# A change to a kernel

A Trainium2 kernel in raw Bass. Each change is traced through the code before it is run; then its result is given, and at the end why.

## The inputs

From the reference program:

~~~python
kernel_name = 'mk_adaln_d1_jaxref_r8_563a82'
_drawn_inputs = setup_inputs
def setup_inputs(seed: int=0):
    np.random.seed(seed)
    _w = jnp.asarray
    def _L0_attn_setup():
        import jax, jax.numpy as jnp
        import numpy as np
        D_HEAD = 64
        MASK_FILL = -1000000.0
        key = jax.random.key(seed)
        ks = jax.random.split(key, 5)
        batch, seq, d_model, n_heads, d_head = (4, 256, 128, 16, D_HEAD)
        bound_qkv = float(np.sqrt(6.0 / (d_model + n_heads * d_head)))
        bound_out = float(np.sqrt(6.0 / (d_head + n_heads * d_model)))
        return {'resid': jax.random.normal(ks[0], (batch, seq, d_model), dtype=jnp.float32), 'W_Q': jax.random.uniform(ks[1], (d_model, n_heads, d_head), jnp.float32, -bound_qkv, bound_qkv), 'W_K': jax.random.uniform(ks[2], (d_model, n_heads, d_head), jnp.float32, -bound_qkv, bound_qkv), 'W_V': jax.random.uniform(ks[3], (d_model, n_heads, d_head), jnp.float32, -bound_qkv, bound_qkv), 'W_out': jax.random.uniform(ks[4], (d_head, n_heads, d_model), jnp.float32, -bound_out, bound_out), 'b_out': jnp.zeros((d_model,), dtype=jnp.float32)}
    _L0_attn_in = _L0_attn_setup()
    def _L0_ffn_setup():
        import jax, jax.numpy as jnp
        import numpy as np
        from jax import lax
        D = 128
        H = 512
        E = 8
        TOPK = 2
        key = jax.random.key(seed)
        ks = jax.random.split(key, 7)
        s = 0.02
        return {'x': jax.random.normal(ks[0], (2, 256, D), dtype=jnp.float32), 'W1': jax.random.normal(ks[1], (E, D, H), dtype=jnp.float32) * s, 'b1': jnp.zeros((E, H), dtype=jnp.float32), 'W2': jax.random.normal(ks[2], (E, H, D), dtype=jnp.float32) * s, 'b2': jnp.zeros((E, D), dtype=jnp.float32), 'Wr': jax.random.normal(ks[3], (D, E), dtype=jnp.float32) * s, 'br': jnp.zeros((E,), dtype=jnp.float32)}
    _L0_ffn_in = _L0_ffn_setup()
    _L0_c = _w((lambda *s: np.random.randn(*s).astype(np.float32) * 0.05)(16, 128))
    _L0_wmod = _w((lambda *s: np.random.randn(*s).astype(np.float32) * 0.05)(128, 6 * 128) * 128 ** (-0.5))
    _d = {'L0_attn_resid': _L0_attn_in['resid'], 'L0_attn_W_Q': _L0_attn_in['W_Q'], 'L0_attn_W_K': _L0_attn_in['W_K'], 'L0_attn_W_V': _L0_attn_in['W_V'], 'L0_attn_W_out': _L0_attn_in['W_out'], 'L0_attn_b_out': _L0_attn_in['b_out'], 'L0_ffn_W1': _L0_ffn_in['W1'], 'L0_ffn_b1': _L0_ffn_in['b1'], 'L0_ffn_W2': _L0_ffn_in['W2'], 'L0_ffn_b2': _L0_ffn_in['b2'], 'L0_ffn_Wr': _L0_ffn_in['Wr'], 'L0_ffn_br': _L0_ffn_in['br'], 'L0_c': _L0_c, 'L0_wmod': _L0_wmod}
    _x0 = _d['L0_attn_resid']
    _d['L0_attn_resid'] = jax.random.normal(jax.random.fold_in(jax.random.key(seed), 1), (16, 512, 128), dtype=_x0.dtype)
    del _x0
    return _d
def setup_inputs(seed=0):
    import zlib
    import numpy as np
    out = dict(_drawn_inputs(seed))
    spreads = {'L0_attn_b_out': (0.0, 0.338),
     'L0_ffn_b1': (0.0, 0.8),
     'L0_ffn_b2': (0.0, 0.487),
     'L0_ffn_br': (0.0, 0.46)}
    factors = {'L0_attn_W_Q': 8.0,
     'L0_attn_W_K': 8.0,
     'L0_attn_W_V': 4.134,
     'L0_attn_W_out': 4.081,
     'L0_ffn_W1': 5.97,
     'L0_ffn_W2': 5.39,
     'L0_ffn_Wr': 3.655}
    for name, (base, spread) in spreads.items():
        noise = np.random.default_rng([zlib.crc32(name.encode()), seed]).standard_normal(out[name].shape)
        drawn = base * np.exp(spread * noise) if base else spread * noise
        out[name] = jnp.asarray(drawn.astype(out[name].dtype))
    for name, factor in factors.items():
        out[name] = (out[name] * factor).astype(out[name].dtype)
    return out
~~~

## The kernel

This version passes the check below. Parts that the changes do not touch are left out, as marked.

~~~python
from contextlib import ExitStack
import concourse.bass as bass
from concourse import mybir
F32 = mybir.dt.float32
F32R = mybir.dt.float32r
ALU = mybir.AluOpType
ACT = mybir.ActivationFunctionType
AX = mybir.AxisListType
ds = bass.ds
P = 128
EPS = 1e-5
NEG = -1e30
# ... lines 13 to 20 left out
V_CHUNKS_FIRST = [[], [0, 1, 2, 3], [4], [5], [6], [7], [], [8]]
def chunks(p, first, last):
    now = (V_CHUNKS_FIRST if first else V_CHUNKS)[p]
    return [] if last and p == 7 else now
# ... lines 25 to 31 stand in the diff
def ahead_before(e):
    return sum(len(AHEAD[i]) for i in range(e))
def adaln_moe_kernel(nc, resid, W_Q, W_K, W_V, W_out, b_out, W1, b1, W2, b2, Wr, br, c_in, wmod, out):
    B, S, D = resid.shape
    NH, DH = W_Q.shape[1], W_Q.shape[2]
    E, _, H = W1.shape
    NT = S // P
    NP = NH // 2
    HC = H // P
    QK = NH * DH
    SCALE = float(DH) ** -0.5
    assert D == P and S == 512 and DH == 64 and NP == 8 and E == 8 and HC == 4 and B >= 4
    with ExitStack() as ctx:
        def sb(name, shape, dt=F32, at=ctx):
            return at.enter_context(nc.sbuf_tensor(name, shape, dt))
        def sem(name):
            return ctx.enter_context(nc.semaphore(name))
        banks = ctx.enter_context(nc.psum_tensor("banks", [P, 8, 512], F32))
        z_bank, q_bank, k_bank = banks[:, 0, :], banks[:, 1, :], banks[:, 2, :]
        s_banks = [banks[:, 2 + i, :] for i in range(4)]
        o_bank, spare, g_bank = banks[:, 3, :], banks[:, 6, :], banks[:, 7, :]
        V_BANK = [spare, o_bank]
        S_BANK = [s_banks[0:2], s_banks[2:4], [spare, g_bank]]
        T_PAIR, T_PAIR_END = [6, 0, 4], [0, 4, 6]
        T_PLACE = [2, 3, 1]
        x_all = sb("x_all", [P, B * NT, D])
        ident = sb("ident", [P, P])
        mod_cols = sb("mod_cols", [P, 6, B])
# ... lines 60 to 70 left out
        xn = sb("xn", [P, NT, D])
        hf = sb("hf", [P, S])
        def pair(per, b, p):
            return per * NP * b + per * p
        def wait_alone(engine, semaphore, count):
            engine.wait_ge(semaphore, count)
            engine.nop(nofuse=True)
# ... lines 78 to 102 left out
        def turned(u, first_bank):
            two = banks[:, first_bank:first_bank + 2, :]
            if u < 2:
                return (probs_T[:, u, 0:1024].rearrange("p (j a s) -> p j a s", a=2, s=DH),
# ... lines 107 to 112 stand in the diff
            return before(*before(b, p))
        def three_before(b, p):
            return before(*two_before(b, p))
        def after(b, p):
            return (b, p + 1) if p < NP - 1 else (b + 1, 0)
        x_in = sem("x_in")
        with ExitStack() as pa:
# ... lines 120 to 130 left out
            attn_T = sa("attn_T", [P, S])
# ... lines 132 to 137 left out
        with ExitStack() as pb:
# ... lines 139 to 191 left out
            Y_LAST = [banks[:, 5, 0:2 * P], banks[:, 0, 0:2 * P]]
            hT_bank, wT_bank, out_bank = banks[:, 6, :], banks[:, 6, :], banks[:, 7, :]
# ... lines 194 to 212 left out
            r_stat, r_mv, r_eps, r_rstd, r_xn = (sem(f"r_{n}") for n in ("stat", "mv", "eps", "rstd", "xn"))
            r_T_ps, r_full, r_hi, r_lo = (sem(f"r_{n}") for n in ("T_ps", "full", "hi", "lo"))
# ... lines 215 to 249 left out
            z_ps = sem("z_ps")
            v_ps = sem("v_ps")
            lnT_ps = sem("lnT_ps")
            o_ps = sem("o_ps")
            oT_ps = sem("oT_ps")
# ... lines 255 to 261 left out
            o_half = sem("o_half")
# ... lines 263 to 265 left out
            t_dve = sem("t_dve")
            s_masked = sem("s_masked")
# ... lines 268 to 271 left out
            ln_xn = sem("ln_xn")
            h_rest = sem("h_rest")
            o_gated = sem("o_gated")
            x_mid = sem("x_mid")
# ... lines 276 to 278 left out
            with nc.Block() as block:
                @block.sync
                def _(sp):
# ... lines 282 to 329 left out
                    for half in range(2):
                        sp.wait_ge(y_out, B + half)
                        sp.dma_start(out[B - 1, half * 2 * P:(half + 1) * 2 * P].rearrange("(t p) d -> p t d", p=P),
                                     y_result[:, 2 * half:2 * half + 2, :]).then_inc(stored, 16)
                    sp.wait_ge(stored, 16 * (B + 1))
                @block.gpsimd
                def _(pool):
# ... lines 337 to 342 left out
                    pool.memset(ident[:, :], 0.0).then_inc(pool_zero, 1)
# ... lines 344 to 354 left out
                    for half in range(2):
                        pool.dma_start(raw_wo[half * DH:(half + 1) * DH, :].rearrange("p (n d) -> p n d", n=NP),
                                       wo_v[half]).then_inc(load_w[3], 16)
# ... lines 358 to 361 left out
                    def router_inv_std(b):
                        wait_alone(pool, r_mv, NT * b + NT)
                        pool.tensor_scalar(var_eps[:, :], meanvar[:, :, 1], EPS, 1.0, ALU.add, ALU.mult).then_inc(r_eps, 1)
# ... lines 365 to 368 left out
                    def add_expert(b, e):
# ... lines 370 to 372 left out
                        pool.tensor_tensor(acc[:, :], acc[:, :], y_w[:, :], ALU.add).then_inc(y_summed, 1)
                    def body(b, first, last):
                        for p in range(NP):
# ... lines 376 to 379 left out
                            wait_alone(pool, rden, pair(1, b, p) + 1)
# ... lines 381 to 388 left out
                    def experts(b, first, last):
# ... lines 390 to 393 left out
                        if first:
                            pool.wait_ge(oT_ps, B)
# ... lines 396 to 399 left out
                def _(pe):
# ... lines 401 to 405 left out
                    def project_q(b, p):
                        pe.wait_ge(h_rest, b + 1)
                        if not isinstance(b, int) or b > 0 or p > 0:
                            pe.wait_ge(q_lo, pair(1, b, p))
                        cols = slice(p * P, (p + 1) * P)
                        split_product(q_bank, (wq[0][:, cols], wq[1][:, cols]), h_cols).then_inc(qk_ps, 1)
                    def project_k(b, p):
                        if not isinstance(b, int) or b > 0 or p > 0:
# ... lines 414 to 424 stand in the diff
                            pe.wait_ge(k_lo, pair(1, b, p) + 1)
                        if young and not begin:
                            pe.wait_ge(s_masked, (2, 6, 8)[u])
                        if not young and u > 0:
                            pe.wait_ge(t_dve, pair(2, b, p) - (3, 2)[u - 1])
                        for r in UNITS[u]:
                            n = (r + 1) * P
                            at = ROW_IN_BANK[r]
                            rows = slice(r * P, (r + 1) * P)
                            for q, k, start, stop in ((q_hi2, k_hi2, True, False), (q_lo2, k_hi2, False, False),
                                                      (q_hi2, k_lo2, False, True)):
                                for h in range(2):
                                    own = slice(h * DH, (h + 1) * DH)
                                    mm = pe.matmul(S_BANK[u][h][:, at:at + n], q[own, p % 2, rows],
                                                   k[own, p % 2, 0:n], start=start, stop=stop)
                        mm.then_inc(s_ps, 1)
                    T_HEAD = [(0, r) for r in range(4)] + [(1, r) for r in range(1, 4)] + [(3, 3)]
                    T_UNITS = [[(h, c, r, j * DH) for j, (c, r) in enumerate(T_HEAD)] for h in range(2)]
                    T_UNITS.append([(h, 2, r, (2 * h + r - 2) * DH) for h in range(2) for r in (2, 3)])
                    def transposes(b, p, u, first_bank):
                        for h, c, r, at in T_UNITS[u]:
                            src = ROW_AT[r] + c * P
                            for half in range(2):
                                own = slice(half * DH, (half + 1) * DH)
                                mm = pe.transpose(banks[:, first_bank + half, at:at + DH],
                                                  probs[own, p % 2, h, src:src + P], ident[own, own])
                        mm.then_inc(t_ps, 1)
                    def weigh_values(b, p, bank=z_bank):
                        pe.wait_ge(t_dve, pair(2, b, p) + 2)
                        pe.wait_ge(t_act, pair(1, b, p) + 1)
                        pe.wait_ge(v_done, 8 * b + 4 + 4 * (p // 4))
                        for c in range(NT):
                            for h in range(2):
                                n = S - c * P
                                hc = (2 * p + h) * DH
                                mm = pe.matmul(bank[h * DH:(h + 1) * DH, c * P:S], v_sb[:, c, hc:hc + DH],
                                               probs_T[:, h, KEY_AT[c]:KEY_AT[c] + n], start=(c == 0), stop=(c == NT - 1))
                        mm.then_inc(z_ps, 1)
                    def values(b, p, n, i):
                        t, half = i % 4, (i // 4) % 2
                        if i == 8:
                            pe.wait_ge(h_rest, b + 2)
                        pe.wait_ge(s_masked, pair(8, b, p) + (7, 2)[n])
                        toks, cols = slice(t * P, (t + 1) * P), slice(half * 512, half * 512 + 512)
                        split_product(V_BANK[n], (h_hi[:, toks], h_lo[:, toks]),
                                      (wv[0][:, cols], wv[1][:, cols])).then_inc(v_ps, 1)
                    def project_out(b, half, masked, part=range(4), bank=o_bank):
                        pe.wait_ge(z_done, pair(1, b, 4 * half + 4))
                        pe.wait_ge(s_masked, masked)
                        for i in part:
                            p, begin, end = 4 * half + i, i == 0, i == 3
                            pe.matmul(bank, wo[0][:, p, :], z_hi[:, p, :], start=begin, stop=False)
                            pe.matmul(bank, wo[1][:, p, :], z_hi[:, p, :], start=False, stop=False)
# ... lines 478 to 490 stand in the diff
                            mm = pe.transpose(bank[:, t * P:(t + 1) * P], xn[:, t, :], ident[:, :])
                        mm.then_inc(r_T_ps, 1)
                    def router_products(b):
                        pe.wait_ge(r_full, b + 1)
                        for t in range(NT):
                            mm = pe.matmul(logit_T_bank[32 * t:32 * t + E, :], wr_sb[:, :], hf[:, t * P:(t + 1) * P],
                                           start=True, stop=True)
                        mm.then_inc(logit_T_ps, 1)
                    def router_turn(b):
                        pe.wait_ge(logit_T_ok, b)
                        pe.transpose(banks[:, 7, P:2 * P], logits_T[:, :], ident[:, :]).then_inc(r_logit_ps, 1)
                    def router_logits(b, bank):
                        pe.wait_ge(r_full, b + 1)
                        for t in range(NT):
                            mm = pe.matmul(bank[:, t * E:(t + 1) * E], hf[:, t * P:(t + 1) * P],
                                           wr_sb[:, :], start=True, stop=True)
                        mm.then_inc(r_logit_ps, 1)
                    def weights_T(b, bank=wT_bank):
                        pe.wait_ge(r_w, b + 1)
                        pe.transpose(bank[0:NT * E, 0:P], w_now[:, :, :].rearrange("p t e -> p (t e)"), ident[:, :])\
                            .then_inc(r_wT_ps, 1)
                    def first_chunk(b, e, c, begin):
                        if not begin:
                            pe.wait_ge(hid, HC * expert(b, e - 1) + c + 1)
                        cols = slice(c * P, (c + 1) * P)
                        pe.matmul(banks[:, c, :], w1_hi[:, e, cols], h_hi[:, :], start=True, stop=False)
                        pe.matmul(banks[:, c, :], w1_lo[:, e, cols], h_hi[:, :], start=False, stop=False)
                        pe.matmul(banks[:, c, :], w1_hi[:, e, cols], h_lo[:, :], start=False, stop=True)\
# ... lines 519 to 524 left out
                    def second_layer(b, e, young):
                        y_bank = y_banks[e % 2]
                        if not young:
                            pe.wait_ge(y_weighted, expert(b, e) - 1)
                        for c in range(HC):
# ... lines 530 to 533 left out
                            mm = pe.matmul(y_bank, w2_hi[:, e, c, :], lo, start=False, stop=(c == HC - 1))
                        mm.then_inc(y_ps, 1)
                    def sum_T(b):
                        pe.wait_ge(y_gated, b + 1)
                        for t in range(NT):
                            mm = pe.transpose(out_bank[:, t * P:(t + 1) * P], acc_gated[:, t * P:(t + 1) * P],
                                              ident[:, :])
                        mm.then_inc(out_ps, 1)
                    def body(b, first, last):
                        for p in range(NP):
                            begin, young = first and p == 0, first and p < 2
                            has_next = not (last and p == NP - 1)
                            prev, prev2, nxt = before(b, p), two_before(b, p), after(b, p)
                            done = pair(8, b, p)
                            now = chunks(p, first, last)
                            put = chunk_banks(p, first, last)
                            if p > 0 and 1 in chunk_banks(p - 1, first, last):
                                pe.wait_ge(v_done, 8 * b + chunks(p - 1, first, last)[-1] + 1)
                            if p == 0 and not first:
# ... lines 553 to 567 stand in the diff
                            scores(b, p, 2, begin, young)
                            if not young:
                                weigh_values(*prev2)
                            if begin:
# ... lines 572 to 574 left out
                            if begin:
                                pe.wait_ge(w_split, 2)
                            if has_next:
                                pe.wait_ge(s_masked, done + 1)
# ... lines 579 to 582 left out
                                pe.wait_ge(w_split, 4)
                            for n, i in enumerate(now):
                                if n > 1:
                                    pe.wait_ge(v_done, 8 * b + now[n - 2] + 1)
# ... lines 587 to 600 stand in the diff
                                pe.wait_ge(s_masked, done + 1)
                                router_logits(0, k_bank)
                                project_out(b, 0, done + 2, range(2))
                            if not begin:
# ... lines 605 to 610 stand in the diff
                                transposes(*prev, 0, T_PAIR[0])
                                if not young:
                                    pe.wait_ge(z_done, pair(1, *prev))
                                if has_next:
                                    pe.wait_ge(q_lo, pair(1, *nxt) + 1)
                                pe.nop(nofuse=True)
                                transposes(*prev, 1, T_PAIR[1])
                    def keep_busy(n):
                        for _ in range(n):
                            pe.matmul(spare[:, 0:P], ident[:, :], mask_w[:, 384:512], start=True, stop=True)
                    pe.wait_ge(pool_const, 3)
                    pe.wait_ge(load_c, 16)
                    pe.transpose(g_bank[:, 0:B], c_rows, ident[0:B, 0:B]).then_inc(c_ps, 1)
                    def modulation(bank, js):
                        for j in js:
                            mm = pe.matmul(bank[:, j * B:(j + 1) * B], wmod_sb[:, j * D:(j + 1) * D], silu_c,
                                           start=True, stop=True)
                        mm.then_inc(mod_ps, 1)
# ... lines 629 to 631 left out
                    modulation(s_banks[0], (0, 1))
                    modulation(s_banks[1], (2, 3))
                    for t in range(NT):
                        pe.wait_ge(ln_xn, t + 1)
                        mm = pe.transpose(s_banks[3][:, t * P:(t + 1) * P], xn[:, t, :], ident[:, :])
                    mm.then_inc(lnT_ps, 1)
                    modulation(s_banks[1], (4, 5))
# ... lines 639 to 651 left out
                    pe.transpose(g_bank[:, 64:64 + E], b2_rows, ident[0:E, 0:E]).then_inc(b_ps, 1)
                    keep_busy(8)
                    end = B - 1
# ... lines 655 to 663 left out
                    wait_alone(pe, p_norm, pair(8, end, NP))
# ... lines 665 to 667 left out
                    wait_alone(pe, z_done, pair(1, end, NP - 1))
                    transposes(end, NP - 1, 1, T_PAIR_END[1])
                    pe.wait_ge(o_half, B)
                    first_chunk(0, 0, 3, True)
                    weigh_values(end, NP - 1, banks[:, 6, :])
                    weights_T(0, s_banks[2])
# ... lines 674 to 676 left out
                    project_out(end, 1, pair(8, end, NP), bank=s_banks[3])
                    first_chunk(0, 1, 2, False)
                    first_chunk(0, 1, 3, False)
                    def experts(b, first, last):
                        for e in range(E):
# ... lines 682 to 685 left out
                            if first and e == 4:
                                norm_T(b + 1)
# ... lines 688 to 691 left out
                            if first and e == 2:
                                pe.wait_ge(x_mid, B)
                            if first and e > 0:
                                wait_split(pe, 2, e - 1)
                            if e > 0:
                                second_layer(b, e - 1, first and e < 3)
# ... lines 698 to 704 stand in the diff
                                norm_T(b + 1)
                            if not first and not last and e == 4:
                                pe.wait_ge(y_out, b)
                                router_products(b + 1)
# ... lines 709 to 716 left out
                    for half in range(2):
                        cols = slice(half * 2 * P, (half + 1) * 2 * P)
                        for c in range(HC):
                            if half == 0:
                                pe.wait_ge(hid_lo_ok, HC * expert(B - 1, E - 1) + c + 1)
                            hi, lo = hid_hi[:, (E - 1) % 2, c, cols], hid_lo[:, (E - 1) % 2, c, cols]
                            pe.matmul(Y_LAST[half], w2_hi[:, E - 1, c, :], hi, start=(c == 0), stop=False)
                            pe.matmul(Y_LAST[half], w2_lo[:, E - 1, c, :], hi, start=False, stop=False)
                            mm = pe.matmul(Y_LAST[half], w2_hi[:, E - 1, c, :], lo, start=False, stop=(c == HC - 1))
                        mm.then_inc(y_ps, 1)
                    for t in range(NT):
                        if t % 2 == 0:
                            pe.wait_ge(half_gated, t // 2 + 2)
                        mm = pe.transpose(banks[:, 6 + t // 2, t % 2 * P:(t % 2 + 1) * P], acc_gated[:, t * P:(t + 1) * P],
                                          ident[:, :])
                        if t % 2 == 1:
# ... lines 733 to 743 stand in the diff
                        if reused:
                            act.wait_ge(s_ps, pair(3, b, p) - 3)
                        act.activation(q_hi2[:, p % 2, :], q_bank, ACT.Copy).then_inc(q_hi, 1)
                    def round_k(b, p):
                        act.wait_ge(qk_ps, pair(2, b, p) + 2)
                        act.activation(k_hi2[:, p % 2, :], k_bank, ACT.Copy).then_inc(k_hi, 1)
                    def evac_T(b, p, begin, first_bank=T_PAIR[1]):
                        act.wait_ge(t_ps, pair(3, b, p) + T_PLACE[1])
                        if not begin:
                            act.wait_ge(z_ps, pair(1, b, p))
                        act.activation(*turned(1, first_bank), ACT.Copy).then_inc(t_act, 1)
                    def exponentials(b, p, h, u, rows=None):
                        for i, r in enumerate(UNITS[u]):
                            if rows is not None and r not in rows:
                                continue
                            at, n, col = ROW_AT[r], (r + 1) * P, 4 * h + r
                            act.wait_ge(s_masked, pair(8, b, p) + masked_at(h, u) + i + 1)
                            part = probs[:, p % 2, h, at:at + n]
                            act.activation(part, part, ACT.Exp, bias=neg_max[:, p % 2, col:col + 1], scale=-1.0,
                                           accum_out=denom[:, p % 2, col:col + 1]).then_inc(p_exp, 1)
                    def round_h(b):
                        act.wait_ge(h_full, b + 1)
                        if not isinstance(b, int) or b > 0:
                            act.wait_ge(qk_ps, pair(2, b, 0))
                        act.activation(h_hi[:, :], hf[:, :], ACT.Copy).then_inc(h_rounded, 1)
                    def round_z(b, p, bank=z_bank):
                        act.wait_ge(z_ps, pair(1, b, p) + 1)
                        act.activation(z_hi[:, p, :], bank, ACT.Copy).then_inc(z_rounded, 1)
                    def half_out(b):
                        act.wait_ge(o_ps, 2 * b + 1)
                        if not isinstance(b, int) or b > 0:
                            act.wait_ge(o_gated, b)
                        act.activation(o_part[:, :], o_bank, ACT.Identity, bias=bo_gated[:, ds(b, 1)],
                                       scale=gate_cols[:, 0, ds(b, 1)]).then_inc(o_half, 1)
                    def values_out(b, n, i):
                        cols = slice((i // 4) % 2 * 512, (i // 4) % 2 * 512 + 512)
                        act.wait_ge(v_ps, 8 * b + i + 1)
                        act.activation(v_sb[:, i % 4, cols], V_BANK[n], ACT.Copy).then_inc(v_done, 1)
                    def round_weights(i):
                        (hi, lo), raw, load = flat_w[i], (raw_w + [raw_wo])[i], load_w[i]
                        begin = P if i < 2 else 0
                        act.wait_ge(load, 32 if i == 3 else 16)
                        act.activation(hi[:, begin:QK], raw[:, begin:QK], ACT.Copy).then_inc(w_rounded, 1)
                    def round_first(i):
                        (hi, lo), raw = flat_w[i], raw_w[i]
                        act.wait_ge(load_first[i], 16)
                        act.activation(hi[:, 0:P], raw[:, 0:P], ACT.Copy).then_inc(first_rounded, 1)
                    act.wait_ge(c_ok, 1)
                    act.activation(e_c, c_cols, ACT.Exp, scale=-1.0).then_inc(exp_c, 1)
# ... lines 793 to 812 stand in the diff
                        act.activation(logits_T[:, :], logit_T_bank, ACT.Copy).then_inc(logit_T_ok, 1)
                    def logit_exp(b):
                        act.wait_ge(r_shift, b + 1)
                        act.activation(expd[:, :, :], shifted[:, :, :], ACT.Exp).then_inc(r_exp, 1)
                    def router_round_h(b):
# ... lines 818 to 822 left out
                        act.activation(h_hi[:, :], hf[:, :], ACT.Copy).then_inc(r_hi, 1)
                    def weights_out(b, bank=wT_bank):
# ... lines 825 to 827 left out
                        act.activation(w_T[:, :], bank[0:NT * E, 0:P], ACT.Copy).then_inc(r_wT, 1)
                    def gate_sum(b):
# ... lines 830 to 832 left out
                        act.activation(acc_gated[:, :], acc[:, :], ACT.Identity,
                                       scale=gate_cols[:, 1, ds(b, 1)]).then_inc(y_gated, 1)
# ... lines 835 to 837 left out
                    def hidden_chunk(b, e, c, young):
                        act.wait_ge(hid_ps, HC * expert(b, e) + c + 1)
                        if not young:
                            act.wait_ge(hid_lo_ok, HC * expert(b, e - 2) + c + 1)
                        act.activation(hidden[:, e % 2, c, :], banks[:, c, :], ACT.Gelu,
                                       bias=b1_cols[:, e * HC + c:e * HC + c + 1]).then_inc(hid, 1)
# ... lines 844 to 853 left out
                    def front(b, p, first, last):
                        begin = first and p == 0
                        has_next = not (last and p == NP - 1)
                        prev, nxt = before(b, p), after(b, p)
# ... lines 858 to 860 left out
                        if begin:
# ... lines 862 to 867 left out
                        if has_next and not begin:
                            round_q(*nxt, True)
                        exponentials(b, p, 1, 1, [0])
                        if has_next and not begin:
# ... lines 872 to 879 left out
                    def rear(b, p, first, last):
                        begin = first and p == 0
                        prev = before(b, p)
                        now = chunks(p, first, last)
                        put = chunk_banks(p, first, last)
# ... lines 885 to 893 stand in the diff
                        if p == 6 and last:
                            router_round_h(0)
                        exponentials(b, p, 1, 2)
                        if not begin:
                            evac_T(*prev, first and p == 1)
                        if begin:
# ... lines 900 to 906 left out
                    round_z(B - 1, NP - 2, banks[:, 4, :])
# ... lines 908 to 911 left out
                    evac_T(B - 1, NP - 1, False, T_PAIR_END[1])
                    hidden_chunk(0, 0, 2, True)
                    round_w(1, 7)
                    round_z(B - 1, NP - 1, banks[:, 6, :])
                    weights_out(0, s_banks[2])
# ... lines 917 to 921 left out
                    def experts(b, first, last):
                        for e in range(E):
                            young = first and e < 2
# ... lines 925 to 961 left out
                def _(dve):
# ... lines 963 to 970 left out
                    def ln_apply(b, tiles=range(NT)):
                        dve.wait_ge(ln_rstd, b + 1)
                        if not isinstance(b, int) or b > 0:
                            dve.wait_ge(lnT_ps, b)
                        for t in tiles:
                            dve.tensor_scalar(xn[:, t, :], x_all[:, ds(b * NT + t, 1), :].rearrange("p a d -> p (a d)"),
                                              meanvar[:, t, 0:1], rstd[:, t:t + 1], ALU.subtract, ALU.mult)\
                                .then_inc(ln_xn, 1)
                    def rest_h(b):
                        dve.wait_ge(h_rounded, b + 1)
                        dve.tensor_tensor(h_lo[:, :], hf[:, :], h_hi[:, :].bitcast(F32), ALU.subtract).then_inc(h_rest, 1)
                    def rest_q(b, p):
                        dve.wait_ge(q_hi, pair(1, b, p) + 1)
                        dve.tensor_tensor(q_lo2[:, p % 2, :], q_bank, q_hi2[:, p % 2, :].bitcast(F32),
                                          ALU.subtract).then_inc(q_lo, 1)
                    def rest_k(b, p):
                        dve.wait_ge(k_hi, pair(1, b, p) + 1)
                        dve.tensor_tensor(k_lo2[:, p % 2, :], k_bank, k_hi2[:, p % 2, :].bitcast(F32),
                                          ALU.subtract).then_inc(k_lo, 1)
                    def evac_T(b, p, u, begin, first_bank):
                        dve.wait_ge(t_ps, pair(3, b, p) + T_PLACE[u])
                        if not begin:
                            dve.wait_ge(z_ps, pair(1, b, p))
                        dve.tensor_copy(*turned(u, first_bank)).then_inc(t_dve, 1)
                    def mask_and_max(b, p, h, u):
                        wait_alone(dve, s_ps, pair(3, b, p) + u + 1)
                        for r in UNITS[u]:
                            at, n, col = ROW_AT[r], (r + 1) * P, ROW_IN_BANK[r]
                            dve.tensor_tensor_reduce(out=probs[:, p % 2, h, at:at + n],
                                                     in0=S_BANK[u][h][:, col:col + n],
                                                     in1=mask_w[:, 512 - n:512], scale=-SCALE, scalar=BIG,
                                                     op0=ALU.add, op1=ALU.min,
                                                     accum_out=neg_max[:, p % 2, 4 * h + r:4 * h + r + 1])\
                                .then_inc(s_masked, 1)
                    def invert_sums(b, p):
                        dve.wait_ge(p_exp, pair(8, b, p) + 8)
                        dve.reciprocal(rdenom[:, p % 2, :], denom[:, p % 2, :]).then_inc(rden, 1)
                    def rest_z(b, p, bank=z_bank):
                        dve.wait_ge(z_rounded, pair(1, b, p) + 1)
                        dve.tensor_tensor(z_lo[:, p, :], bank, z_hi[:, p, :].bitcast(F32), ALU.subtract)\
                            .then_inc(z_done, 1)
                    def gate_attention(b, bank=o_bank):
                        dve.wait_ge(o_ps, 2 * b + 2)
                        dve.wait_ge(o_half, b + 1)
                        if not isinstance(b, int) or b > 0:
# ... lines 1016 to 1026 stand in the diff
                        ins.then_inc(dve_chain, 1)
                        dve.wait_ge(dve_chain, done[0])
                    def link_alone(ins):
                        done[0] += 1
                        ins.then_inc(dve_chain, 1)
                        wait_alone(dve, dve_chain, done[0])
                    def split_weights(i):
                        (hi, lo), raw = flat_w[i], (raw_w + [raw_wo])[i]
                        begin = P if i < 2 else 0
                        dve.wait_ge(w_rounded, i + 1)
                        dve.tensor_tensor(lo[:, begin:QK], raw[:, begin:QK], hi[:, begin:QK].bitcast(F32), ALU.subtract)\
# ... lines 1038 to 1043 left out
                    def gate(g):
                        raw, sign, mag = mod_cols[:, (2, 5)[g], :], g_sign[g], g_mag[g]
# ... lines 1046 to 1064 left out
                    dve.tensor_scalar(mod_cols[:, 1, :], mod_cols[:, 1, :], 1.0, None, ALU.add).then_inc(mod_ok, 1)
# ... lines 1066 to 1085 left out
                    def norm_stats(b):
                        links[0] = 0
                        if isinstance(b, int) and b == 0:
                            dve.wait_ge(x_mid, 1)
# ... lines 1090 to 1094 left out
                    def norm_rows(b, tiles=range(NT)):
                        dve.wait_ge(r_rstd, b + 1)
                        if isinstance(b, int) and b == 0:
                            dve.wait_ge(lnT_ps, B)
                        for t in tiles:
                            dve.tensor_scalar(xn[:, t, :], tile_of(x_all, b, t), meanvar[:, t, 0:1], rstd[:, t:t + 1],
                                              ALU.subtract, ALU.mult).then_inc(r_xn, 1)
# ... lines 1102 to 1127 left out
                    def rest_chunk(b, e, c, young):
                        hi, full = hid_hi[:, e % 2, c, :], hidden[:, e % 2, c, :]
# ... lines 1130 to 1134 left out
                        else:
                            own_before = 2 * expert(b, e) - ahead_before(e if in_first else E)
                            own = [i for i in (2, 3) if not (in_first and i in AHEAD[e])].index(c) + 1
                            dve.wait_ge(hid, HC * expert(b, e) + c + 1)
                            if not young:
                                dve.wait_ge(y_ps, expert(b, e - 1))
                            dve.tensor_copy(hi, full).then_inc(hid_hi_dve, 1)
                            dve.wait_ge(hid_hi_dve, own_before + own)
                        dve.tensor_tensor(hid_lo[:, e % 2, c, :], full, hi.bitcast(F32), ALU.subtract)\
                            .then_inc(hid_lo_ok, 1)
                    def weigh_expert(b, e, begin):
                        dve.wait_ge(y_ps, expert(b, e) + 1)
                        dve.wait_ge(w_laid[e], 16 * (b + 1))
                        if e == 0 and not begin:
# ... lines 1149 to 1151 left out
                        dve.scalar_tensor_tensor(out=acc[:, :] if e == 0 else y_w[:, :], in0=y_banks[e % 2],
                                                 scalar=b2_cols[:, e:e + 1], in1=w_rows[:, e, :],
                                                 op0=ALU.add, op1=ALU.mult).then_inc(y_weighted, 1)
                    def finish(b, begin):
                        dve.wait_ge(out_ps, b + 1)
                        if not begin:
                            dve.wait_ge(stored, 16 * b)
                        dve.tensor_tensor(y_result[:, :, :], out_bank.rearrange("p (t d) -> p t d", t=NT),
# ... lines 1160 to 1169 stand in the diff
                            rest_k(*nxt)
                        mask_and_max(b, p, 1, 1)
                        mask_and_max(b, p, 0, 2)
                        mask_and_max(b, p, 1, 2)
                    def rear(b, p, first, last):
                        begin, early = first and p == 0, first and p < 2
                        prev, nxt = before(b, p), after(b, p)
# ... lines 1177 to 1187 left out
                        if has_next and not begin:
# ... lines 1189 to 1198 left out
                            router_rest_h(0)
                        if first and p in (2, 5):
                            gate(p // 3)
                        if first and p == 5:
# ... lines 1203 to 1212 stand in the diff
                    invert_sums(end, NP - 1)
                    choose(0, k_bank[:, 0:NT * E].rearrange("p (t e) -> p t e", t=NT))
                    split_expert(1, 2)
                    rest_z(end, NP - 2, banks[:, 4, :])
                    split_expert(1, 3)
                    evac_T(end, NP - 1, 2, False, T_PAIR_END[2])
                    evac_T(end, NP - 1, 0, False, T_PAIR_END[0])
# ... lines 1220 to 1222 left out
                    rest_z(end, NP - 1, banks[:, 6, :])
# ... lines 1224 to 1227 left out
                    gate_attention(end, s_banks[3])
                    def experts(b, first, last):
                        for e in range(E):
                            young = first and e < 2
# ... lines 1232 to 1235 left out
                            for c in range(HC):
                                if e == 7 and c == 1 and not first and not last:
                                    router_rest_h(b + 1)
                                if first and e == 1 and c == 2:
                                    add_attention(end, s_banks[3])
                                if not (first and e == 0):
                                    rest_chunk(b, e, c, young)
# ... lines 1243 to 1259 left out
                    dve.scalar_tensor_tensor(out=acc_gated[:, :], in0=y_w[:, :], scalar=gate_cols[:, 1, B - 1:B],
                                             in1=acc_gated[:, :], op0=ALU.mult, op1=ALU.add).then_inc(half_gated, 1)
                    dve.wait_ge(w_laid[E - 1], 16 * B)
                    dve.wait_ge(half_gated, 1)
                    for half in range(2):
                        cols = slice(half * 2 * P, (half + 1) * 2 * P)
                        dve.wait_ge(y_ps, expert(B - 1, E - 1) + half + 1)
                        dve.scalar_tensor_tensor(out=acc[:, cols], in0=Y_LAST[half],
                                                 scalar=b2_cols[:, E - 1:E], in1=w_rows[:, E - 1, cols],
                                                 op0=ALU.add, op1=ALU.mult).then_inc(half_weighed, 1)
                        dve.wait_ge(half_weighed, half + 1)
                        dve.scalar_tensor_tensor(out=acc_gated[:, cols], in0=acc[:, cols], scalar=gate_cols[:, 1, B - 1:B],
                                                 in1=acc_gated[:, cols], op0=ALU.mult, op1=ALU.add).then_inc(half_gated, 1)
                    dve.wait_ge(stored, 16 * (B - 1))
                    for half in range(2):
                        dve.wait_ge(out_ps, B + half)
# ... lines 1276 to 1297 left out
~~~

## The check

Each version is built for the chip and then run in the instruction-level simulator with its race detector on. The run must end, and the outputs must be finite and agree with the reference within bounds. A version can fail by a data race, a semaphore race, a deadlock, NaN or inf, wrong values, a read of memory that it has not written, or a refusal by the build. The simulator fills memory that was never written with NaN and refuses most reads of bytes that still belong to an earlier tile.

## Change 1, to the kernel above

~~~diff
--- before.py
+++ after.py
@@ -25,7 +25,7 @@
 KEY_AT = {0: 0, 1: 512, 3: 896, 2: 1024}
 def chunk_banks(p, first, last):
     n = len(chunks(p, first, last))
-    return [1] if n == 1 and p not in (4, 5) else [i % 2 for i in range(n)]
+    return [1] if n == 1 else [i % 2 for i in range(n)]
 def masked_at(h, u):
     return (h, 2 + 2 * h, 6 + h)[u]
 AHEAD = [[], [2, 3], [2, 3], [2, 3], [2, 3], [2], [], [2]]
@@ -107,6 +107,9 @@
                         two.rearrange("p a (j s) -> p j a s", s=DH))
             return (probs_T[:, :, 1024:1280].rearrange("p h (r a s) -> p h r a s", a=2, s=DH),
                     two[:, :, 0:256].rearrange("p a (h r s) -> p h r a s", h=2, s=DH))
+        side = banks[:, 4:6, 256:512].rearrange("p a (t s) -> p t a s", s=DH)
+        def in_halves(x):
+            return x.rearrange("p (t a s) -> p t a s", a=2, s=DH)
         def before(b, p):
             return (b, p - 1) if p > 0 else (b - 1, NP - 1)
         def two_before(b, p):
@@ -414,11 +417,15 @@
                             pe.wait_ge(k_lo, pair(1, b, p))
                         cols = slice(p * P, (p + 1) * P)
                         split_product(k_bank, (wk[0][:, cols], wk[1][:, cols]), h_cols).then_inc(qk_ps, 1)
+                    def turn_beside(tiles):
+                        for t, tile in enumerate(tiles):
+                            for half in range(2):
+                                own = slice(half * DH, (half + 1) * DH)
+                                mm = pe.transpose(side[:, t, half, :], tile[own, :], ident[own, own])
+                        return mm
                     def h_transposes(b):
-                        pe.wait_ge(ln_xn, NT * b + NT)
-                        for t in range(NT):
-                            mm = pe.transpose(o_bank[:, t * P:(t + 1) * P], xn[:, t, :], ident[:, :])
-                        mm.then_inc(lnT_ps, 1)
+                        wait_alone(pe, ln_xn, NT * b + NT)
+                        turn_beside([xn[:, t, :] for t in range(NT)]).then_inc(lnT_ps, 1)
                     def scores(b, p, u, begin, young):
                         if u == 0:
                             pe.wait_ge(q_lo, pair(1, b, p) + 1)
@@ -478,13 +485,17 @@
                             mm = pe.matmul(bank, wo[0][:, p, :], z_lo[:, p, :], start=False, stop=end)
                         if end:
                             mm.then_inc(o_ps, 1)
-                    def attention_T(b, masked, bank=o_bank):
+                    def attention_T_beside(b):
+                        wait_alone(pe, o_gated, b + 1)
+                        turn_beside([attn_T[:, t * P:(t + 1) * P] for t in range(NT)]).then_inc(oT_ps, 1)
+                    def attention_T(b, bank):
                         pe.wait_ge(o_gated, b + 1)
-                        if masked is not None:
-                            pe.wait_ge(s_masked, masked)
                         for t in range(NT):
                             mm = pe.transpose(bank[:, t * P:(t + 1) * P], attn_T[:, t * P:(t + 1) * P], ident[:, :])
                         mm.then_inc(oT_ps, 1)
+                    def norm_T_beside(b):
+                        wait_alone(pe, r_xn, NT * b + NT)
+                        turn_beside([xn[:, t, :] for t in range(NT)]).then_inc(r_T_ps, 1)
                     def norm_T(b, bank=hT_bank):
                         pe.wait_ge(r_xn, NT * b + NT)
                         for t in range(NT):
@@ -553,15 +564,15 @@
                                 pe.wait_ge(v_done, 8 * b + 1)
                             if p == 3 and not first:
                                 pe.wait_ge(o_gated, b)
+                            if p == 7 and not last:
+                                pe.wait_ge(o_half, b + 1)
+                            scores(b, p, 0, begin, young)
                             if p == 5 and not first:
                                 pe.wait_ge(x_mid, b)
                             if p == 6 and not last:
                                 pe.wait_ge(h_full, b + 2)
                             if p == 6 and last:
                                 pe.wait_ge(r_full, 1)
-                            if p == 7 and not last:
-                                pe.wait_ge(o_half, b + 1)
-                            scores(b, p, 0, begin, young)
                             scores(b, p, 1, begin, young)
                             if begin:
                                 pe.wait_ge(b_ok, 1)
@@ -587,14 +598,6 @@
                                 values(b, p, put[n], i)
                             if p == 2 and not first:
                                 project_out(b - 1, 1, done + 2)
-                            if p == 4 and not first:
-                                attention_T(b - 1, done + 2)
-                            if p == 5 and not last:
-                                pe.wait_ge(s_masked, done + 2)
-                                h_transposes(b + 1)
-                            if p == 5 and last:
-                                pe.wait_ge(s_masked, done + 2)
-                                norm_T(0, o_bank)
                             if p == 6 and not last:
                                 project_out(b, 0, done + 2)
                             if p == 7 and last:
@@ -605,6 +608,12 @@
                                 pe.wait_ge(s_masked, done + 6)
                                 wait_alone(pe, p_norm, pair(8, *prev) + 8)
                                 transposes(*prev, 2, T_PAIR[2])
+                                if p == 4 and not first:
+                                    attention_T_beside(b - 1)
+                                if p == 5 and not last:
+                                    h_transposes(b + 1)
+                                if p == 5 and last:
+                                    norm_T_beside(0)
                                 if 0 in put:
                                     pe.wait_ge(v_done, 8 * b + now[len(put) - 1 - put[::-1].index(0)] + 1)
                                 wait_alone(pe, s_masked, done + 8)
@@ -698,7 +707,7 @@
                             elif not first:
                                 second_layer(b - 1, E - 1, False)
                             if first and e == 1:
-                                attention_T(end, None, s_banks[3])
+                                attention_T(end, s_banks[3])
                             if not first and e == 3:
                                 sum_T(b - 1)
                             if not first and not last and e == 3:
@@ -733,11 +742,11 @@
                             mm.then_inc(out_ps, 1)
                 @block.scalar
                 def _(act):
-                    def h_evac(b, bank=o_bank):
+                    def h_evac(b, full, turned_h):
                         act.wait_ge(lnT_ps, b + 1)
                         if not isinstance(b, int) or b > 0:
                             act.wait_ge(h_rest, b)
-                        act.activation(hf[:, :], bank, ACT.Identity, bias=mod_cols[:, 0, ds(b, 1)],
+                        act.activation(full, turned_h, ACT.Identity, bias=mod_cols[:, 0, ds(b, 1)],
                                        scale=mod_cols[:, 1, ds(b, 1)]).then_inc(h_full, 1)
                     def round_q(b, p, reused):
                         act.wait_ge(qk_ps, pair(2, b, p) + 1)
@@ -793,20 +802,20 @@
                     round_first(0)
                     round_first(1)
                     act.wait_ge(mod_ok, 1)
-                    h_evac(0, s_banks[3])
+                    h_evac(0, hf[:, :], s_banks[3])
                     round_h(0)
                     round_weights(0)
                     round_q(0, 0, False)
                     round_k(0, 0)
                     round_weights(1)
                     round_weights(2)
-                    def router_h_evac(b, bank=hT_bank):
+                    def router_h_evac(b, full=hf[:, :], turned_h=hT_bank):
                         act.wait_ge(r_T_ps, b + 1)
                         if not isinstance(b, int) or b > 0:
                             act.wait_ge(r_lo, b)
                         else:
                             act.wait_ge(h_rest, B)
-                        act.activation(hf[:, :], bank, ACT.Identity, bias=mod_cols[:, 3, ds(b, 1)],
+                        act.activation(full, turned_h, ACT.Identity, bias=mod_cols[:, 3, ds(b, 1)],
                                        scale=mod_cols[:, 4, ds(b, 1)]).then_inc(r_full, 1)
                     def logits_out(b):
                         act.wait_ge(logit_T_ps, b)
@@ -885,9 +894,9 @@
                         for n, i in zip(put[1:], now[1:]):
                             values_out(b, n, i)
                         if p == 5 and not last:
-                            h_evac(b + 1)
+                            h_evac(b + 1, in_halves(hf[:, :]), side)
                         if p == 5 and last:
-                            router_h_evac(0, o_bank)
+                            router_h_evac(0, in_halves(hf[:, :]), side)
                         if p == 6 and not last:
                             round_h(b + 1)
                             half_out(b)
@@ -1016,11 +1025,14 @@
                             dve.wait_ge(oT_ps, b)
                         dve.scalar_tensor_tensor(out=attn_T[:, :], in0=bank, scalar=gate_cols[:, 0, ds(b, 1)],
                                                  in1=o_part[:, :], op0=ALU.mult, op1=ALU.add).then_inc(o_gated, 1)
-                    def add_attention(b, bank=o_bank):
+                    def add_attention(b, bank=None):
                         dve.wait_ge(oT_ps, b + 1)
                         xs = x_all[:, ds(b * NT, NT), :]
-                        dve.tensor_tensor(xs, bank.rearrange("p (t d) -> p t d", t=NT), xs, ALU.add)\
-                            .then_inc(x_mid, 1)
+                        if bank is None:
+                            xs, turned_o = xs.rearrange("p t (a s) -> p t a s", s=DH), side
+                        else:
+                            turned_o = bank.rearrange("p (t d) -> p t d", t=NT)
+                        dve.tensor_tensor(xs, turned_o, xs, ALU.add).then_inc(x_mid, 1)
                     done = [0]
                     def link(ins):
                         done[0] += 1
@@ -1160,10 +1172,10 @@
                                           x_all[:, ds(b * NT, NT), :], ALU.add).then_inc(y_out, 1)
                     def front(b, p, first, last):
                         begin, nxt = first and p == 0, after(b, p)
+                        if not begin:
+                            invert_sums(*before(b, p))
                         mask_and_max(b, p, 0, 0)
                         mask_and_max(b, p, 1, 0)
-                        if not begin:
-                            invert_sums(*before(b, p))
                         mask_and_max(b, p, 0, 1)
                         if begin:
                             rest_q(*nxt)
@@ -1203,10 +1215,11 @@
                             gate_bias()
                         if p == 2 and not first:
                             gate_attention(b - 1)
+                        if not begin:
+                            evac_T(*prev, 2, first and p == 1, T_PAIR[2])
                         if p == 4 and not first:
                             add_attention(b - 1)
                         if not begin:
-                            evac_T(*prev, 2, first and p == 1, T_PAIR[2])
                             evac_T(*prev, 0, first and p == 1, T_PAIR[0])
                     batches_from_middle(dve, front, rear, 6)
                     end = B - 1
~~~

### Trace

1. The hunks, in order.
- `chunk_banks`: a single chunk at p = 4, 5 now takes index 1 (`V_BANK[1]`, bank 3).
- `side`: banks 4 and 5, columns 256:512, shape [p, t=4, a=2, s=64]. `in_halves` gives the same view of a 512-wide row.
- `turn_beside`: eight transposes into `side`; `h_transposes` uses it (`ln_xn`, `lnT_ps`).
- `attention_T_beside` (`o_gated`, `oT_ps`) and `norm_T_beside` (`r_xn`, `r_T_ps`) are new; `attention_T` loses `masked`.
- The `x_mid`, `h_full`, `r_full` waits move from before `scores(b, p, 0)` to before `scores(b, p, 1)`.
- The old bank-3 calls at p = 4, 5 go, with their `s_masked` waits at `done + 2`.
- The new calls follow `transposes(*prev, 2, T_PAIR[2])`.
- The expert-phase `attention_T` call drops `None`.
- `h_evac` and `router_h_evac` take `full, turned_h`; the p = 5 calls read `side`.
- `add_attention` reads `side` by default.
- `invert_sums` moves to the head of `front`.
- `evac_T(*prev, 2, ...)` moves before `add_attention`.

2. Bank map. `s_banks` are banks 2 to 5. `S_BANK[0]` is 2,3, `S_BANK[1]` is 4,5, `S_BANK[2]` is 6,7. `T_PAIR[2] = 4`, so unit 2 goes to banks 4 and 5. Its offsets `(2 * h + r - 2) * DH` are 0, 64, 128, 192, hence columns 0:256, and `turned(2, 4)` reads `two[:, :, 0:256]`. `side` has other columns of those same two banks, on all 128 partitions.

3. Shapes and layout. `tile[own, :]` is [64, 128], the output `side[:, t, half, :]` is [128, 64] fp32 in one bank. Half 0 (row tile 0) goes to bank 4 and half 1 (row tile 64) to bank 5, so two row tiles never share a bank. For `xn`, half `a` holds tokens a·64 to a·64+63, landing at `hf` column t·128 + a·64 + s, which is the token index. For `attn_T`, half `a` holds features, matching `"p t (a s) -> p t a s"` on `xs`. The ScalarE and VectorE operands have three free dims, and the add has one PSUM input. All eight [128, 64] pieces are written before `lnT_ps`, `oT_ps` or `r_T_ps` counts; the Trainium skill, "TensorE: Matmul & The Clock Gate", states that matmuls end in program order, so one increment on the last covers them.

4. Is the `s_masked` wait that went with the removed calls replaced? The new calls follow `pe.wait_ge(s_masked, done + 6)`. `masked_at(h, 1)` is 2 and 4 and `masked_at(0, 2)` is 6, so counts 3 to 6 are the reads of banks 4 and 5. At b = 0, p = 5 that is 46. The score reads are over before `side` is written.

5. Is `side` read before the next scores overwrite it? At p = 5, `x_mid >= b` stands before `scores(b, p, 1)` and covers `add_attention(b - 1)`. At p = 6, `h_full >= b + 2` covers `h_evac(b + 1)`; for b = 0 the count is 2, one from the prologue and one from this call. In the last batch `r_full >= 1` covers `router_h_evac(0)`. The moved waits guard the right banks.

6. Are the `side` writes ordered with the VectorE read of unit 2? First trip, b = 0, p = 5, prev = (0, 4).
- TensorE: `transposes(0, 4, 2, 4)` raises `t_ps` to 3·4 + 1 = 13. Next come `wait_alone(pe, ln_xn, 8)` and eight writes into banks 4 and 5, then `lnT_ps` = 2.
- VectorE: `evac_T(0, 4, 2, ...)` waits `t_ps >= 12 + T_PLACE[2] = 13` and `z_ps >= 4`, copies banks 4 and 5, and raises `t_dve` to 9. `z_ps` = 4 comes from `weigh_values(0, 3)`, issued earlier in this trip, before the transposes.
- Read after the writes? That needs a wait on `lnT_ps >= 2` or `t_ps >= 14`. The `t_ps >= 14` wait belongs to `evac_T(*prev, 0, ...)`, which comes after this copy. The printed `lnT_ps` wait in `ln_apply(1)` is for 1.
- Writes after the read? That needs `t_dve >= 9`. The last TensorE waits on `t_dve` are `weigh_values(0, 3)` at 8 and the score waits at 10 − 3 = 7 and 10 − 2 = 8. `ln_xn` comes from `ln_apply`, and no printed call of it stands after the unit-2 copy in `rear`.
The Trainium skill, "PSUM — Partial Sum Buffer", states that two engines on one bank and quadrant collide even on disjoint columns, reads against reads included. The same increment, `t_ps` = 13, releases the VectorE read just as TensorE goes on to write those banks. This is a bank conflict with no ordering line.

7. Middle trip, b = 1, p = 4, prev = (1, 3). `t_ps` reaches 24 + 9 + 1 = 34. `attention_T_beside(0)` waits only `o_gated >= 1`, already met by the p = 3 wait. On VectorE the `oT_ps >= 1` wait sits inside `add_attention`, which the last hunk places after the unit-2 copy. The copy therefore runs outside that wait, and the conflict repeats. Last batch, p = 5: `norm_T_beside(0)` waits `r_xn >= 4` only, with the same result.

8. ScalarE against VectorE at p = 5. `h_evac(1, ...)` waits `lnT_ps >= 2` and `h_rest >= 1`, then reads banks 4 and 5. Neither wait implies `t_dve >= 9`, and the VectorE copy does not wait on `h_full`. Two readers share the banks, a second unordered pair. Parts of both `rear` bodies are left out; the printed lines hold no such order.

9. `chunk_banks`. In the first batch p = 4 has [6] and p = 5 has [7]; `V_CHUNKS` is left out. `values(..., 1, i)` waits `s_masked >= done + 2` before writing bank 3. The next trip begins with `if p > 0 and 1 in chunk_banks(p - 1, ...)`, waiting `v_done >= 7` at p = 5 and `>= 8` at p = 6, before `scores(b, p, 0)` writes banks 2 and 3. `0 in put` is false, so `put[::-1].index(0)` is not evaluated. Bank 3 is handed over properly.

10. Can the moves deadlock? `invert_sums(prev)` needs `p_exp` at prev + 8. At p = 6 the last exponentials of p = 5 follow `h_evac`, which needs `lnT_ps`. TensorE gives that in trip 5 after `s_masked >= 46`, `p_norm` of pair 4 and `ln_xn`, none from VectorE's trip 6 by the printed lines. `add_attention` at p = 4 needs `oT_ps`, given before TensorE's wait at `done + 8`, which VectorE has passed in `front`. No cycle shows. Each semaphore keeps one increment per call, so the counts stand.

11. Weighing. Layouts, operands and counts hold, and the bytes of `side` are disjoint from unit 2, so values would be right. The lack of order in step 6 is fixed in the code, whatever the schedule, and is reached in batch 0 at p = 5; steps 7 and 8 come with or after it. The forecast is a data race, a PSUM bank conflict on banks 4 and 5 between `turn_beside` and `evac_T(*prev, 2, ...)`.

Verdict before the run: it fails with a data race (chance of passing: 13 in 100).

### Result

The version failed with a data race.

~~~text
PsumBankConflict: PSUM bank conflict (core 0): DVE READ(banks) and the earlier PE WRITE(banks) both use PSUM bank 4, partitions 0-31, and nothing orders them: the earlier instruction is PE instruction #448 and engine DVE is only synchronized with PE instructions through #441.
Prior Instruction I-1281 :  PE Matmult out=[dt.float32@banks_set+2496:[[4096, 128], [1, 64]]] in=[dt.float32@ident_set:[[128, 64], [1, 64]], dt.float32@xn_set+384:[[512, 64], [1, 128]]] start_tensor_calc=True stop_tensor_calc=True is_transpose=True tile_size=(64, 128) tile_position=(0, 0) 
Current Instruction I-6686 : DVE TensorCopy wait:S[z_ps]>=4 out=[dt.float32@probs_T_set+1024:[[2560, 128], [1280, 2], [1, 256]]] in=[dt.float32@banks_set+2048:[[4096, 128], [64, 4], [512, 2], [1, 64]]]  update:S[t_dve]++1
~~~

## Trying a fix

Step 6 found it: the DVE TensorCopy waiting `z_ps` >= 4 is `evac_T(0, 4, 2, ...)`, and the PE transpose of `xn` into bank 4 is from `h_transposes(1)`. A `t_dve` wait before each beside call also mends steps 7 and 8.

~~~diff
--- before.py
+++ after.py
@@ -609,4 +609,6 @@
                                 wait_alone(pe, p_norm, pair(8, *prev) + 8)
                                 transposes(*prev, 2, T_PAIR[2])
+                                if p == 5 or (p == 4 and not first):
+                                    wait_alone(pe, t_dve, pair(2, *prev) + 1)
                                 if p == 4 and not first:
                                     attention_T_beside(b - 1)
~~~

The unit-2 copy is the odd `t_dve` increment, so 9 at b = 0, p = 5 puts it before the `side` writes, and `lnT_ps`, `oT_ps` or `r_T_ps` then orders each `side` reader after it. The new risk is a cycle through ScalarE, whose `h_evac` now waits on that copy. `round_z` must already precede `evac_T` there, and the printed lines between them hold none. Left-out waits remain a small risk. Chance of passing: 84 in 100.

The patched version passed the check.

The pass confirms that ordering VectorE's unit-2 copy before the `side` writes clears the conflict and brings no cycle; the patched version was not run on a chip. This is a cure. TensorE gives up overlapping that copy with the `side` transposes; every hunk of the change stays. Step 7's places and step 8's pair were patched but not tested alone. The call of `round_z` in ScalarE's `front` and that of `rest_z` in VectorE's `rear` are left out. The place of `round_z` was inferred from TensorE's `z_done` wait before `transposes(*prev, 1, ...)` and from the printed lines between `h_evac` and `evac_T`.

## Why change 1 failed

The deciding rule stands in the Trainium skill, "PSUM — Partial Sum Buffer": two engines on one bank and quadrant collide even on disjoint columns, reads against reads included. Before the change the turned tiles went to bank 3, and in that window banks 4 and 5 held only the unit-2 tiles.

A run on a chip can be harmed: that page reports status 1004 and wrong read data when such accesses overlap (not run).

The trace in hindsight. Step 6 decided it, and the message bears it out. Step 6 rested on the left-out place of `ln_apply` in VectorE's code; the message settles that `ln_xn` gave no order. Step 8's pair, `h_evac` against the unit-2 copy, rested on left-out parts of `rear` and was not run by itself. The patched version orders it through `lnT_ps`, which TensorE now raises after its `t_dve` wait. Step 7's repeats were not run alone; the same wait covers them. Steps 9 and 10 rested partly on left-out lines; the patched version keeps those hunks and passes.

To carry over. When a change packs a new PSUM result into spare columns of a bank, list every engine's access to that bank. Check that semaphore waits, directly or through a chain, order each pair of accesses by two different engines that share a quadrant, two reads included. A semaphore raised before the new writes does not cover them.
